# A change to a kernel

A Trainium2 kernel in raw Bass. Each change is traced through the code before it is run; then its result is given, and at the end why.

## The inputs

From the reference program:

~~~python
kernel_name = 'mk_vit_tower_postln_d4_tok_img256_r4_822c09'
~~~

The reference program's inputs, by name, type and shape:

~~~text
x: float32 [16, 3, 96, 96]
L0_tok_W: float32 [64, 768]
L0_tok_b: float32 [64]
L0_attn_ln_w: float32 [64]
L0_attn_ln_b: float32 [64]
L0_attn_Wu: float32 [64, 128]
L0_attn_bu: float32 [128]
L0_attn_Wv: float32 [64, 128]
L0_attn_bv: float32 [128]
L0_attn_Wbase: float32 [64, 128]
L0_attn_bbase: float32 [128]
L0_attn_q_w: float32 [1, 128]
L0_attn_q_b: float32 [1, 128]
L0_attn_k_w: float32 [1, 128]
L0_attn_k_b: float32 [1, 128]
L0_attn_w_rel: float32 [2047]
L0_attn_Wo: float32 [128, 64]
L0_attn_bo: float32 [64]
L0_ffn_gate_w: float32 [64, 8]
L0_ffn_gate_b: float32 [8]
L0_ffn_w1: float32 [8, 64, 256]
L0_ffn_b1: float32 [8, 256]
L0_ffn_w2: float32 [8, 256, 64]
L0_ffn_b2: float32 [8, 64]
L1_attn_nu_log: float32 [64]
L1_attn_theta_log: float32 [64]
L1_attn_gamma_log: float32 [64]
L1_attn_B_re: float32 [64, 64]
L1_attn_B_im: float32 [64, 64]
L1_attn_C_re: float32 [64, 64]
L1_attn_C_im: float32 [64, 64]
L1_ffn_router_w: float32 [8, 64]
L1_ffn_w1: float32 [8, 64, 64]
L1_ffn_b1: float32 [8, 64]
L1_ffn_w2: float32 [8, 64, 64]
L1_ffn_b2: float32 [8, 64]
L2_attn_Wq: float32 [64, 64]
L2_attn_Wk: float32 [64, 64]
L2_attn_Wv: float32 [64, 64]
L2_attn_Wo: float32 [64, 64]
L2_ffn_gamma: float32 [64]
L2_ffn_beta: float32 [64]
L2_ffn_Wr: float32 [64, 8]
L2_ffn_br: float32 [8]
L2_ffn_W1: float32 [8, 64, 128]
L2_ffn_b1: float32 [8, 128]
L2_ffn_W2: float32 [8, 128, 64]
L2_ffn_b2: float32 [8, 64]
L3_attn_W: float32 [64, 64]
L3_ffn_W1: float32 [64, 256]
L3_ffn_b1: float32 [256]
L3_ffn_Wg: float32 [256, 8]
L3_ffn_bg: float32 [8]
L3_ffn_Wd: float32 [8, 256, 64]
L3_ffn_bd: float32 [8, 64]
~~~

## The kernel

This version passes the check below. Parts that the changes do not touch are left out, as marked.

~~~python
from contextlib import ExitStack
import numpy as np
import concourse.bass as bass
from concourse import mybir
ALU = mybir.AluOpType
ACT = mybir.ActivationFunctionType
AX = mybir.AxisListType.X
F32 = mybir.dt.float32
BF16 = mybir.dt.bfloat16
I32 = mybir.dt.int32
P = 128
IMAGES, SIDE, PATCH, CHANNELS = 16, 96, 16, 3
POS = (SIDE // PATCH) ** 2
TOK = IMAGES * POS
D = 64
HALF = TOK // 2
TT, NT = 96, HALF // 96
PER = IMAGES // 2
IN_K = CHANNELS * PATCH * PATCH // P
E = 8
CAP = -(-5 * TOK // (4 * E))
MPE = 1024
HEADS, DH, TOP = 4, 16, 8
SPAD = 40
QT = 5
FT = 5
NEG = -1.0e30
EPS = 1e-5
FMAX = 3.4028234e38
PI = float(np.pi)
WIDTHS = [
# ... lines 32 to 45 left out
OFF = {}
# ... lines 47 to 50 left out
WCOLS = _at
GROUPS = {"tok": ("tok_w", "gamma_log"), "a0": ("bu", "bo_row"), "f0": ("gate_w", "w1_0"), "f0b": ("w2_0", "w2_0"),
          "cen": ("lru_c1", "b2_2"), "r1": ("lru_b1", "w1_1"), "r2": ("wq2", "w1_2"), "r3": ("W3", "Wd")}
CONST_WIDTHS = [("ident", P), ("ident2", P), ("centre", P), ("mean", 2), ("rope_c", POS), ("rope_s", POS), ("sign", 1),
                ("first", E)]
COFF = {}
# ... lines 57 to 60 left out
CCOLS = _at
BCONST_WIDTHS = [("ones_tri", 2 * TT), ("ident", P), ("id2", D), ("selk", QT * P)]
BOFF = {}
_at = 0
for _name, _w in BCONST_WIDTHS:
    BOFF[_name] = (_at, _at + _w)
    _at += _w
BCOLS = _at
SEL1, SEL2 = 2 * E * P, E * P
SEMS = """tok_w const bconst sels maskk patch0 patch1 patch2 patch3 patch4 patch5
w_a0 w_f0 w_f0b w_cen w_r1 w_r2 w_r3
rows_c wo_c cen_c rows_zero still topped replaced filled idrep
acc sq xc var sd rs bc hp xn
dve_step act_step pool_step
lru_exp lru_ang lru_sin lru_tab
proj_base proj_base_sw proj_v proj_u silu_base silu_v silu_u rope_in q_ready k_ready qk_done kern_ready ctx_done uc_ready
logits exp_in exp_out onehot counted comb_split comb_turned comb_t ctf_ready gates z_done act_out gated y_done
guard_read guarded
lru_u lru_w
k_done q_done v2_done q_hi q_parts k_parts k_bounce k_bcast v2_ready score_mm score_red exp2_in exp2_out
prob2 prob2_t prob2_copied ctx2_done ctx2_ready
# ... lines 82 to 84 left out
def tower(nc, patches, weights, consts, bconsts, sels, maskk, scratch, out):
    with ExitStack() as ctx:
        def sb(name, shape, dt=F32):
            return ctx.enter_context(nc.sbuf_tensor(name, shape, dt))
        S = {n: ctx.enter_context(nc.semaphore(n)) for n in SEMS}
        X = sb("patch_sb", [P, IN_K, TOK])
        WT = sb("weights_sb", [P, WCOLS])
        CT = sb("consts_sb", [P, CCOLS])
        BT = sb("bconsts_sb", [P, BCOLS], BF16)
        SL = sb("selectors", [P, SEL1 + SEL2], BF16)
        def w(name, rows=P, r0=0):
            a, b = OFF[name]
            return WT[r0:r0 + rows, a:b]
        def c(name, rows=P, r0=0):
            a, b = COFF[name]
            return CT[r0:r0 + rows, a:b]
        def cb(name, rows=P, r0=0):
            a, b = BOFF[name]
            return BT[r0:r0 + rows, a:b]
        HP = sb("h", [P, HALF])
        XN = sb("xn", [P, HALF])
        XC = sb("centred", [P, HALF])
        SQ = sb("squares", [P, HALF])
        SD = sb("std", [P, 4 * NT])
        RS = sb("rstd", [TT, 4 * NT])
        eps = sb("eps", [P, 2])
        ones = sb("ones", [1, HALF])
        csum = sb("row_sums", [P, 32])
        U, B1, B2 = (sb(n, [P, TOK]) for n in ("u_sb", "base_sb", "base_sw_sb"))
        V = sb("v_sb", [P, 8, P])
        QP, QS, KP, KS = (sb(n, [P, TOK]) for n in ("qp", "qs", "kp", "ks"))
        QF, KF = sb("q_rot", [P, TOK]), sb("k_rot", [P, TOK])
        ST, KT = sb("s_biased", [P, 8, POS]), sb("kernel_T", [P, 8, POS])
        UC = sb("u_ctx", [P, TOK])
        lg = sb("logits_sb", [P, 2 * NT, E])
        ex = sb("exp_sb", [P, 2 * NT, E])
        t8 = [sb(f"gate_tmp{i}", [P, 2 * NT, E]) for i in range(4)]
# ... lines 122 to 126 left out
        CTF = sb("combine_parts_T32", [P, HALF])
        idle_in = sb("idle_operand", [P, 512], BF16)
        RING, GRING = 8, 4
        HR = sb("hidden", [P, RING, 2, HALF])
        HG = sb("hidden_gated", [P, GRING, 2, HALF])
        RY = sb("guard_y", [P, HALF])
# ... lines 133 to 142 left out
        WC, WS = sb("lru_wc", [P, TOK]), sb("lru_ws", [P, TOK])
        QA = sb("q_parts12", [P, QT * P], BF16)
        QB = sb("q_part3_sel", [P, QT * P], BF16)
        q2b = sb("q2_tmp", [D, QT * P], BF16)
        qres = sb("q_rest", [P, QT * P])
        KB = sb("k_parts_img", [P, POS * D], BF16)
        k1f = sb("k_rest", [TT, NT * P])
        kp3 = sb("k_parts_tok", [TT, 3, NT * P], BF16)
        SC = sb("scores", [P, QT, HEADS, SPAD])
        REP = sb("scores_rest", [P, QT, HEADS, SPAD])
        PR = sb("probs", [P, QT, HEADS, 64])
        top = sb("top8", [P, QT, HEADS, 8])
        d20 = [sb(f"row_stat{i}", [P, QT * HEADS]) for i in range(2)]
        PT = sb("probs_T", [P, 2, QT * P])
        VB = sb("v_blockdiag", [P, 2, IMAGES, 2 * DH])
        CX = sb("ctx2_sb", [P, HALF])
        XT = sb("x3_T", [P, HALF])
# ... lines 160 to 162 left out
        ET = sb("probs3_T", [POS, 8, P])
        HB = sb("h_by_image", [POS, PER, P])
        HH = HR[:, 0:2, :, :].rearrange("p c h n -> p c (h n)")
        G3 = sb("gates3_T", [E, FT, P])
        YM = X[:, :, :].rearrange("p k t -> p (k t)")[:, 0:FT * E * D].rearrange("p (i e d) -> p i e d", e=E, d=D)
        YR = sb("y3_sum", [P, FT, D])
        R = sb("residual", [P, FT, D])
        stat = sb("ln_stat_sb", [P, FT, 6])
        mv = sb("ln_mean_var", [P, FT, 2])
        O = sb("out_sb", [P, FT, D])
        warm = sb("table_warm", [1, 32])
        PS = ctx.enter_context(nc.psum_tensor("ps", [P, 8, 512], F32))
        ZA, ZB, G, YB, MB = 0, 2, 4, 6, 7
        def two(bank, rows=P, r0=0):
            return PS[r0:r0 + rows, bank:bank + 2, 0:HALF]
        def flat2(bank, n, rows=P):
            return PS[0:rows, bank:bank + 2, :].rearrange("p b f -> p (b f)")[:, 0:n]
        def halves(ap):
            return ap.rearrange("p (h n) -> p h n", h=2)
        psY = PS[:, YB, 0:HALF]
        psVar = PS[0:TT, G, 0:2 * NT]
        psBC = PS[:, G + 1, 0:HALF]
        psBC2 = PS[:, G, 0:HALF]
        psL = PS[0:TT, MB, 0:2 * NT * E].rearrange("p (i e) -> p i e", e=E)
        psN = PS[0:TT, MB, 64:64 + 2 * NT * E].rearrange("p (i e) -> p i e", e=E)
        psCT = PS[0:6 * E, MB, 128:128 + HALF // 2].bitcast(BF16)
        def cols(t):
            return slice(t * TT, (t + 1) * TT)
        def rows(h):
            return slice(h * 64, h * 64 + 64)
        def img(b):
            return (b % 2) * 64, b // 2
        FFN = {0: (2 * E, lambda ch: ch // 2), 1: (E // 2, lambda ch: ch), 2: (E, lambda ch: ch)}
        BASE = {0: 0, 1: 2 * E, 2: 2 * E + E // 2}
        GBASE = {0: 0, 1: E, 2: E + E // 2}
        CHUNKS = 2 * E + E // 2 + E
        block = ctx.enter_context(nc.Block())
        @block.sync
        def _(sp):
            def load(group, sem):
                a, b = OFF[GROUPS[group][0]][0], OFF[GROUPS[group][1]][1]
                sp.dma_start(WT[:, a:b], weights[:, a:b]).then_inc(S[sem], 16)
            load("tok", "tok_w")
            for k in range(IN_K):
                sp.dma_start(X[:, k, :], patches[k]).then_inc(S[f"patch{k}"], 16)
            sp.dma_start(CT[:, :], consts).then_inc(S["const"], 16)
            load("a0", "w_a0")
            load("cen", "w_cen")
            load("f0", "w_f0")
            sp.dma_start(BT[:, :], bconsts).then_inc(S["bconst"], 16)
            sp.wait_ge(S["rows_zero"], 3)
            sp.dma_start(SL[0:6 * E, :], sels).then_inc(S["sels"], 16)
            load("f0b", "w_f0b")
            load("r1", "w_r1")
            sp.dma_start(KB[112:120, :], maskk).then_inc(S["maskk"], 16)
            for g in ("r2", "r3"):
                load(g, "w_" + g)
            for part in range(3):
                sp.wait_ge(S["k_parts"], part + 1)
                sp.dma_start(scratch[part].rearrange("(g p) e -> p g e", p=TT),
                             kp3[:, part, :].rearrange("p (g e) -> p g e", e=D)).then_inc(S["k_bounce"], 16)
            sp.wait_ge(S["k_bounce"], 3 * 16)
            sp.dma_start(KB[64:64 + 3 * IMAGES, :],
                         scratch.rearrange("a (b n) e -> (a b) (n e)", b=IMAGES)).then_inc(S["k_bcast"], 16)
            sp.wait_ge(S["hp"], 8 + FT)
            for i in range(4):
                at = (i // 2) * HALF + (i % 2) * P
                sp.dma_start(out[at:at + P, :], O[:, i, :]).then_inc(S["stored"], 16)
            for h in range(2):
                sp.dma_start(out[h * HALF + 2 * P:(h + 1) * HALF, :], O[32 * h:32 * h + 32, 4, :]).then_inc(S["stored"], 16)
            sp.wait_ge(S["stored"], 6 * 16)
        @block.gpsimd
        def _(pool):
            steps = [0]
            def link(ins):
                steps[0] += 1
                ins.then_inc(S["pool_step"], 1)
                pool.wait_ge(S["pool_step"], steps[0])
            def gates32(n):
                pool.wait_ge(S["comb_t"], n + 1)
                pool.tensor_copy(CTF[0:6 * E, :], CT3[0:6 * E, :]).then_inc(S["ctf_ready"], 1)
            fills = [(eps[:, 0:1], EPS), (eps[:, 1:2], EPS * EPS), (ones[:, :], 1.0), (SC[:, :, :, :], NEG), (PR[:, :, :, SPAD:64], 0.0), (VB[:, :, :, :], 0.0),
                     (warm[:, :], 0.0), (rr[:, :], 1.0),
                     (mv[:, :, :], 1.0)]
            for n, (t, value) in enumerate(fills):
                pool.memset(t, value).then_inc(S["filled"], 1)
            pool.wait_ge(S["filled"], len(fills))
            pool.wait_ge(S["lru_exp"], 2)
            link(pool.tensor_scalar(par[:, 4:5], par[:, 2:3], 1.0 / (2 * PI), None, ALU.mult))
            link(pool.tensor_copy(kint[:, :], par[:, 4:5]))
            link(pool.tensor_copy(par[:, 7:8], kint[:, :]))
            hi = float(np.float32(6.28125))
            link(pool.tensor_scalar(par[:, 4:5], par[:, 7:8], -hi, par[:, 2:3], ALU.mult, ALU.add))
            link(pool.tensor_scalar(par[:, 4:5], par[:, 7:8], -(2 * PI - hi), par[:, 4:5], ALU.mult, ALU.add))
            pool.tensor_scalar(par[:, 4:5], par[:, 4:5], 3.1415925, -3.1415925, ALU.min, ALU.max)\
                .then_inc(S["lru_ang"], 1)
            link(pool.memset(ck[:, 0:1], 1.0))
            link(pool.memset(sk[:, 0:1], 0.0))
            link(pool.memset(rr[:, 0:TOK:POS], 0.0))
            pool.wait_ge(S["bconst"], 16)
            pool.tensor_copy(KB[0:64, :].rearrange("p (s e) -> p s e", s=POS),
                             cb("id2", 64).unsqueeze(1).to_broadcast([64, POS, D])).then_inc(S["idrep"], 1)
            pool.wait_ge(S["idrep"], 1)
            pool.tensor_copy(QB[64:120, :], cb("selk", 56, 64)).then_inc(S["idrep"], 1)
            pool.wait_ge(S["idrep"], 2)
            gates32(0)
            pool.wait_ge(S["lru_sin"], 2)
            link(pool.tensor_scalar(rr[:, :], rr[:, :], par[:, 1:2], None, ALU.mult))
            link(pool.tensor_copy(sk[:, 1:2], par[:, 5:6]))
            link(pool.tensor_scalar(tt1[:, 0:1], par[:, 6:7], par[:, 6:7], -2.0, ALU.mult, ALU.mult))
            link(pool.tensor_scalar(ck[:, 1:2], tt1[:, 0:1], 1.0, None, ALU.add))
            known = 1
            while known < POS - 1:
                n = min(known, POS - 1 - known)
                cz, sz = ck[:, known:known + 1], sk[:, known:known + 1]
                cj, sj = ck[:, 1:n + 1], sk[:, 1:n + 1]
                new = slice(known + 1, known + n + 1)
                link(pool.tensor_scalar(tt1[:, 0:n], sj, sz, None, ALU.mult))
                link(pool.tensor_scalar(tt2[:, 0:n], sj, cz, None, ALU.mult))
                link(pool.tensor_scalar(ck[:, new], cj, cz, None, ALU.mult))
                link(pool.tensor_scalar(sk[:, new], cj, sz, None, ALU.mult))
                link(pool.tensor_tensor(ck[:, new], ck[:, new], tt1[:, 0:n], ALU.subtract))
                link(pool.tensor_tensor(sk[:, new], sk[:, new], tt2[:, 0:n], ALU.add))
                known += n
            pool.tensor_scalar(Cin[:, :], ck[:, :], par[:, 3:4], None, ALU.mult).then_inc(S["lru_tab"], 1)
            pool.tensor_scalar(Sin[:, :], sk[:, :], par[:, 3:4], c("sign"), ALU.mult, ALU.mult).then_inc(S["lru_tab"], 1)
            pool.tensor_scalar(Cout[:, :], ck[:, :], c("sign"), None, ALU.mult).then_inc(S["lru_tab"], 1)
            pool.tensor_scalar(Sout[:, :], sk[:, :], -1.0, None, ALU.mult).then_inc(S["lru_tab"], 1)
            gates32(1)
            gates32(2)
        @block.tensor
        def _(pe):
            mm = pe.matmul
            def idle(n, bank):
                for _ in range(n):
                    mm(PS[:, bank, :], idle_in[:, 0:P], idle_in[:, :], start=True, stop=True)
            def variance(k):
                idle(1, ZA)
                pe.wait_ge(S["sq"], k + 1)
                for t in range(NT):
                    last = mm(psVar[:, 2 * t:2 * t + 2], SQ[:, cols(t)], c("mean"), start=True, stop=True)
                last.then_inc(S["var"], 1)
            def broadcast(dst, at):
                for t in range(NT):
                    for h in range(2):
                        last = mm(dst[rows(h), cols(t)], RS[:, at + 2 * t + h:at + 2 * t + h + 1].to_broadcast([TT, D]),
                                  c("ident", TT)[:, 0:TT], start=True, stop=True)
                last.then_inc(S["bc"], 1)
            def spread(k):
                idle(2, ZA)
                pe.wait_ge(S["rs"], k + 1)
                broadcast(psBC, 0)
                idle(2, ZA)
            def residual(name, stop=False):
                mm(psY, c(name), HP[:, :], start=True, stop=stop, skip_group_check=True)
            def logits(n, src, weight):
                for t in range(NT):
                    last = mm(PS[0:TT, MB, 2 * E * t:2 * E * (t + 1)], src[:, cols(t)], w(weight), start=True, stop=True)
                last.then_inc(S["logits"], 1)
            def ffn(n, src):
                chunks, gate_of = FFN[n]
                w1 = w(f"w1_{n}").rearrange("p (c f) -> p c f", f=P)
                w2 = w(f"w2_{n}").rearrange("p (c d) -> p c d", d=D)
                sel = (SL[:, 0:SEL1] if n != 1 else SL[:, SEL1:SEL1 + SEL2]).rearrange("p (g h f) -> p g h f", h=2, f=P)
                def up(ch):
                    z = ZA if ch % 2 == 0 else ZB
                    if ch >= 2:
                        pe.wait_ge(S["act_out"], BASE[n] + ch - 1)
                    for h in range(2):
                        last = mm(PS[:, z + h, 0:HALF], w1[rows(h), ch, :], src[rows(h), :], start=True, stop=True)
                    last.then_inc(S["z_done"], 1)
                def gate(g, before):
                    for h in range(2):
                        if before > 0:
                            pe.wait_ge(S["gated"], 2 * (BASE[n] + before - 1) + h + 1)
                        mm(PS[:, G + h, 0:HALF], sel[:, g, h, :], CT3[:, :], start=True, stop=True)\
                            .then_inc(S["gates"], 1)
                def down(ch):
                    pe.wait_ge(S["gated"], 2 * (BASE[n] + ch) + 2)
                    for h in range(2):
                        last = mm(PS[rows(h), YB, 0:HALF], w2[:, ch, :], HG[:, ch % GRING, h, :],
                                  start=False, stop=(ch == chunks - 1), skip_group_check=True)
                    last.then_inc(S["y_done"], 1)
# ... lines 346 to 348 left out
                if n == 0:
# ... lines 350 to 353 left out
                    for k in range(2 * NT - 1):
                        later = 2 * NT - 1 - k
                        last = mm(psN[:, k + 1:2 * NT, :], tri[:, 0, :],
                                  ohb[:, k, :].unsqueeze(1).to_broadcast([TT, later, E]),
                                  start=False, stop=(later == 1), skip_group_check=True)
                    last.then_inc(S["counted"], 1)
                for ch in range(early[0], early[1]):
                    up(ch)
                idle(2, G)
                pe.wait_ge(S["comb_split"], n + 1)
                for t in range(NT):
                    last = pe.transpose(psCT[:, cols(t)], comb3[:, 2 * t:2 * t + 2, :].rearrange("p i e -> p (i e)"),
                                        cb("ident", TT)[:, 0:TT])
                last.then_inc(S["comb_turned"], 1)
                if n == 1:
                    residual("ident2")
                if n == 2:
                    residual("ident")
                pe.wait_ge(S["comb_t"], n + 1)
                pe.wait_ge(S["sels"], 16)
                for ch in range(chunks):
                    if ch == 0 or gate_of(ch) != gate_of(ch - 1):
                        gate(gate_of(ch), ch)
                    if ch == 0:
                        pe.wait_ge(S["ctf_ready"], n + 1)
                        mm(psY, w(f"b2_{n}"), CTF[:, :], start=(n == 0), stop=False, skip_group_check=True)
                    if ch > 0:
                        down(ch - 1)
                    if early[1] + ch < chunks:
                        up(early[1] + ch)
                down(chunks - 1)
            pe.wait_ge(S["still"], 1)
            pe.wait_ge(S["rows_c"], 2)
            pe.wait_ge(S["filled"], 3)
            mm(psY, w("tok_b_row", 1), ones[0:1, :], start=True, stop=False, skip_group_check=True)
            tokw = w("tok_w").rearrange("p (k d) -> p k d", k=IN_K)
            for k in range(IN_K):
                pe.wait_ge(S[f"patch{k}"], 16)
                for h in range(2):
                    last = mm(PS[rows(h), YB, 0:HALF], tokw[:, k, :], X[:, k, h * HALF:(h + 1) * HALF],
                              start=False, stop=(k == IN_K - 1), skip_group_check=True)
            last.then_inc(S["acc"], 1)
            for j in range(2):
# ... lines 397 to 435 left out
            pe.wait_ge(S["silu_u"], 1)
            pe.wait_ge(S["wo_c"], 1)
            pe.wait_ge(S["hp"], 1)
            residual("ident")
            mm(psY, w("bo_row", 1), ones[0:1, :], start=False, stop=False, skip_group_check=True)
            pe.wait_ge(S["uc_ready"], 1)
            for h in range(2):
                last = mm(PS[rows(h), YB, 0:HALF], w("Wo"), UC[:, h * HALF:(h + 1) * HALF],
                          start=False, stop=True, skip_group_check=True)
            last.then_inc(S["acc"], 1)
            variance(1)
            pe.wait_ge(S["xc"], 2)
            pe.wait_ge(S["w_f0"], 16)
            logits(0, XC, "gate_w")
            spread(1)
            pe.wait_ge(S["w_f0b"], 16)
            pe.wait_ge(S["hp"], 2)
            ffn(0, HP)
            pe.wait_ge(S["guard_read"], 1)
            residual("ident")
            pe.wait_ge(S["guarded"], 1)
            mm(psY, c("centre"), RY[:, :], start=False, stop=True, skip_group_check=True).then_inc(S["acc"], 1)
            variance(2)
            spread(2)
            pe.wait_ge(S["w_r1"], 16)
            pe.wait_ge(S["hp"], 3)
            for bank, name in ((ZA, "lru_b1"), (ZB, "lru_b2")):
                for h in range(2):
                    last = mm(PS[:, bank + h, 0:HALF], w(name)[rows(h), :], HP[rows(h), :], start=True, stop=True)
                last.then_inc(S["lru_u"], 1)
            pe.wait_ge(S["cen_c"], 1)
            residual("ident")
            idle(9, MB)
            for which, (name, src) in enumerate((("lru_c1", WC), ("lru_c2", WS))):
                pe.wait_ge(S["lru_w"], which + 1)
                for h in range(2):
                    last = mm(PS[rows(h), YB, 0:HALF], w(name), src[:, h * HALF:(h + 1) * HALF],
                              start=False, stop=(which == 1), skip_group_check=True)
            last.then_inc(S["acc"], 1)
            variance(3)
            pe.wait_ge(S["xc"], 4)
            logits(1, XC, "router_w")
            spread(3)
            pe.wait_ge(S["hp"], 4)
            ffn(1, HP)
            variance(4)
            spread(4)
            pe.wait_ge(S["w_r2"], 16)
            pe.wait_ge(S["hp"], 5)
            for t in range(NT):
                last = mm(PS[0:TT, ZA, t * P:(t + 1) * P], HP[:, cols(t)], w("wk"), start=True, stop=True)
            last.then_inc(S["k_done"], 1)
            for h in range(2):
                last = mm(PS[:, ZB + h, 0:HALF], w("wq2")[rows(h), :],
                          HP[rows(h), :].rearrange("p (b n) -> p n b", n=POS), start=True, stop=True)
            last.then_inc(S["q_done"], 1)
            for b8 in range(PER):
                for hp in range(2):
                    for h in range(2):
                        last = mm(PS[hp * 64:hp * 64 + POS, G + h, b8 * 32:(b8 + 1) * 32],
                                  HP[rows(h), b8 * POS:(b8 + 1) * POS],
                                  w("wv2")[rows(h), hp * 32:(hp + 1) * 32], start=True, stop=True)
            last.then_inc(S["v2_done"], 1)
            residual("ident")
            idle(8, MB)
            pe.wait_ge(S["q_parts"], 3)
            idle(4, MB)
            pe.wait_ge(S["idrep"], 2)
            pe.wait_ge(S["maskk"], 16)
            pe.wait_ge(S["k_bcast"], 16)
            n = 0
            for j in range(QT):
                for g in range(j + 1):
                    keys = min(8, POS - 8 * g)
                    if n >= 4:
                        pe.wait_ge(S["score_red"], n - 3)
                    k2 = 120 if g == j else 112
                    mm(PS[:, n % 4, 0:keys * D].rearrange("p (s e) -> p s e", e=D), QA[:, j * P:(j + 1) * P],
                       cb("id2").unsqueeze(1).to_broadcast([P, keys, D]), start=True, stop=False)
                    mm(PS[:, n % 4, 0:keys * D], QB[0:k2, j * P:(j + 1) * P],
                       KB[0:k2, g * 8 * D:(g * 8 + keys) * D], start=False, stop=True).then_inc(S["score_mm"], 1)
                    n += 1
            pe.wait_ge(S["score_red"], n)
            idle(7, MB)
            pe.wait_ge(S["topped"], QT * HEADS)
            idle(7, MB)
            pe.wait_ge(S["replaced"], QT * HEADS)
            idle(7, MB)
            pe.wait_ge(S["exp2_in"], 1)
# ... lines 525 to 536 left out
            for b8 in range(PER):
                for pair in range(2):
                    for h in range(2):
                        src = PT[:, pair, :].rearrange("p (j h n b) -> p h b j n", j=QT, h=2, b=8)
                        last = mm(PS[h * 64 + pair * 32:h * 64 + pair * 32 + 32, MB, b8 * SPAD:(b8 + 1) * SPAD]
                                  .rearrange("p (j n) -> p j n", j=QT),
                                  VB[:, pair, h * PER + b8, :], src[:, h, b8], start=True, stop=True)
            last.then_inc(S["ctx2_done"], 1)
            idle(2, ZA)
            pe.wait_ge(S["ctx2_ready"], 1)
            mm(psY, w("wo2"), CX[:, :], start=False, stop=True, skip_group_check=True).then_inc(S["acc"], 1)
            variance(5)
            pe.wait_ge(S["rs"], 6)
            broadcast(psBC2, 2 * NT)
            spread(5)
            pe.wait_ge(S["xn"], 2)
            logits(2, XN, "Wr")
            pe.wait_ge(S["hp"], 6)
            ffn(2, XN)
            variance(6)
            spread(6)
            pe.wait_ge(S["w_r3"], 16)
            pe.wait_ge(S["hp"], 7)
            mm(PS[:, ZB, 0:HALF], w("W3"), HP[:, :], start=True, stop=True).then_inc(S["x3_done"], 1)
            for b8 in range(PER):
                last = pe.transpose(PS[0:POS, G + b8 // 4, (b8 % 4) * P:(b8 % 4 + 1) * P],
                                    HP[:, b8 * POS:(b8 + 1) * POS], c("ident"))
            last.then_inc(S["h3_t"], 1)
            residual("ident")
            pe.wait_ge(S["x3_ready"], 1)
            for b8 in range(PER):
# ... lines 568 to 589 left out
            spread(7)
            pe.wait_ge(S["hp"], 8)
            w13 = w("w1_3").rearrange("p (c f) -> p c f", c=2)
            for ch in range(2):
# ... lines 594 to 597 left out
            def tok3(i, ch):
                return HH[:, ch, i * P:min(TOK, (i + 1) * P)]
            def n3(i):
                return P if i < 4 else 64
# ... lines 602 to 609 left out
            for i in range(FT):
                for ch in range(2):
                    last = mm(PS[0:n3(i), MB, i * E:(i + 1) * E], tok3(i, ch), w("Wg")[:, ch * E:(ch + 1) * E],
                              start=(ch == 0), stop=(ch == 1))
            last.then_inc(S["logits"], 1)
            wd = w("Wd").rearrange("p (c f) -> p c f", c=2)
            for i in range(FT):
# ... lines 617 to 632 left out
        def _(act):
            steps = [0]
            def link(ins):
                steps[0] += 1
                ins.then_inc(S["act_step"], 1)
                act.wait_ge(S["act_step"], steps[0])
            def square(k, sem, count):
                act.wait_ge(S[sem], count)
                act.activation(SQ[:, :], psY, ACT.Square).then_inc(S["sq"], 1)
                act.wait_ge(S["var"], k + 1)
                if k == 5:
                    act.activation(SD[0:TT, 2 * NT:4 * NT], psVar, ACT.Sqrt, bias=eps[0:TT, 1:2], scale=1.0 + EPS)\
                       .then_inc(S["sd"], 1)
                act.activation(SD[0:TT, 0:2 * NT], psVar, ACT.Sqrt, bias=eps[0:TT, 0:1]).then_inc(S["sd"], 1)
            tables = [0]
            def table(func):
                tables[0] += 1
                act.activation(warm[:, tables[0]:tables[0] + 1], warm[:, 0:1], func)
            def hidden(n, func, chunk):
                for ch in chunk:
                    at = BASE[n] + ch
                    act.wait_ge(S["z_done"], at + 1)
                    if at >= RING:
                        act.wait_ge(S["gated"], 2 * (at - RING) + 2)
                    act.activation(HR[:, at % RING, :, :], two(ZA if ch % 2 == 0 else ZB), func,
                                   bias=w(f"b1_{n}")[:, ch:ch + 1]).then_inc(S["act_out"], 1)
# ... lines 659 to 665 left out
            act.activation(par[:, 6:7], par[:, 4:5], ACT.Sin, scale=0.5).then_inc(S["lru_sin"], 1)
            act.wait_ge(S["filled"], 9)
            table(ACT.Sqrt)
            square(0, "acc", 1)
            table(ACT.Silu)
            act.wait_ge(S["w_a0"], 16)
            act.wait_ge(S["proj_base"], 1)
            act.activation(halves(B1[:, :]), two(ZA), ACT.Silu, bias=w("bbase")).then_inc(S["silu_base"], 1)
            act.wait_ge(S["proj_base_sw"], 1)
            act.activation(halves(B2[:, :]), two(G), ACT.Silu, bias=w("bbase_sw")).then_inc(S["silu_base"], 1)
# ... lines 676 to 719 left out
            table(ACT.Gelu)
            act.wait_ge(S["w_r2"], 16)
            hidden(2, ACT.Gelu, range(1))
            act.wait_ge(S["exp_in"], 3)
# ... lines 724 to 754 left out
            act.wait_ge(S["g3_turned"], 2)
            act.activation(G3[:, 4, 0:64], PS[0:E, MB, 0:64], ACT.Copy).then_inc(S["g3_ready"], 1)
            act.wait_ge(S["ln_aggr"], FT)
            act.activation(SD[:, 0:FT], mv[:, :, 1], ACT.Sqrt, bias=eps[:, 0:1]).then_inc(S["sd"], 1)
        @block.vector
        def _(dve):
            steps = [0]
            def step(ins):
                steps[0] += 1
                ins.then_inc(S["dve_step"], 1)
            def sync():
                dve.wait_ge(S["dve_step"], steps[0])
            def link(ins):
                step(ins)
                sync()
            def centre_rows(a, parts, groups, sem):
                x = WT[0:parts, a:a + groups * D].rearrange("p (g d) -> p g d", d=D)
                link(dve.tensor_reduce(csum[0:parts, 0:groups], x, AX, ALU.add))
                sums = csum[0:parts, 0:groups].unsqueeze(2).to_broadcast([parts, groups, D])
                dve.scalar_tensor_tensor(x, sums, -1.0 / D, x, ALU.mult, ALU.add).then_inc(S[sem], 1)
            def variance(k):
                dve.wait_ge(S["sq"], k + 1)
                dve.tensor_copy(XC[:, :], psY).then_inc(S["xc"], 1)
                dve.wait_ge(S["sd"], k + 1 if k < 5 else k + 2)
                n = 4 * NT if k == 5 else 2 * NT
                dve.reciprocal(RS[:, 0:n], SD[0:TT, 0:n]).then_inc(S["rs"], 1)
            def normalise(k, dst, sem):
                dve.wait_ge(S["bc"], k + 1 if k < 5 else k + 2)
                dve.tensor_tensor(dst, XC[:, :], psBC, ALU.mult).then_inc(S[sem], 1)
            def col(x, p, n):
                return x[0:p, 0:n].unsqueeze(2).to_broadcast([p, n, E])
            def t_(x, p, n):
                return x[0:p, 0:n, :]
            def top_first(dst, score, best, tmp, mxi, p, n):
                link(dve.tensor_tensor(t_(tmp, p, n), t_(score, p, n), col(best, p, n), ALU.is_equal))
                link(dve.tensor_tensor(t_(tmp, p, n), t_(tmp, p, n),
                                       c("first", p).unsqueeze(1).to_broadcast([p, n, E]), ALU.mult))
                link(dve.tensor_reduce(mxi[0:p, 0:n], t_(tmp, p, n), AX, ALU.max))
                link(dve.tensor_tensor(t_(dst, p, n), t_(tmp, p, n), col(mxi, p, n), ALU.is_equal))
            def split_gates(n):
                link(dve.tensor_copy(comb3[:, :, 0:E], comb[0:TT, :, :]))
                link(dve.tensor_tensor(t8[1][0:TT, :, :], comb[0:TT, :, :], comb3[:, :, 0:E], ALU.subtract))
                link(dve.tensor_copy(comb3[:, :, E:2 * E], t8[1][0:TT, :, :]))
                dve.tensor_tensor(comb3[:, :, 2 * E:3 * E], t8[1][0:TT, :, :], comb3[:, :, E:2 * E],
                                  ALU.subtract).then_inc(S["comb_split"], 1)
                dve.wait_ge(S["comb_turned"], n + 1)
                dve.tensor_copy(CT3[0:6 * E, :], psCT).then_inc(S["comb_t"], 1)
            def top2(n):
                p, k = TT, 2 * NT
                link(dve.tensor_reduce(m6[0][0:p, :], lg[0:p, :, :], AX, ALU.max))
                top_first(t8[2], lg, m6[0], t8[1], m6[3], p, k)
                link(dve.scalar_tensor_tensor(lg[0:p, :, :], t8[2][0:p, :, :], NEG, lg[0:p, :, :], ALU.mult, ALU.add))
                link(dve.tensor_reduce(m6[4][0:p, :], lg[0:p, :, :], AX, ALU.max))
                dve.tensor_tensor(m6[1][0:p, :], m6[4][0:p, :], m6[0][0:p, :], ALU.subtract).then_inc(S["exp_in"], 1)
                top_first(t8[3], lg, m6[4], t8[1], m6[3], p, k)
                dve.wait_ge(S["exp_out"], n + 1)
                step(dve.tensor_scalar(m6[3][0:p, :], m6[2][0:p, :], 0.5, 0.5, ALU.mult, ALU.add))
                link(dve.tensor_scalar(m6[5][0:p, :], m6[2][0:p, :], -0.5, 0.5, ALU.mult, ALU.add))
                step(dve.tensor_tensor(t8[3][0:p, :, :], t8[3][0:p, :, :], col(m6[3], p, k), ALU.mult))
                link(dve.tensor_tensor(t8[2][0:p, :, :], t8[2][0:p, :, :], col(m6[5], p, k), ALU.mult))
                link(dve.tensor_tensor(comb[0:p, :, :], t8[2][0:p, :, :], t8[3][0:p, :, :], ALU.add))
                split_gates(n)
            def gate_hidden(n):
                chunks, gate_of = FFN[n]
                for ch in range(chunks):
                    at = BASE[n] + ch
                    dve.wait_ge(S["act_out"], at + 1)
                    if at >= GRING:
                        dve.wait_ge(S["y_done"], at - GRING + 1)
                    for h in range(2):
                        dve.wait_ge(S["gates"], 2 * (GBASE[n] + gate_of(ch)) + h + 1)
                        dve.tensor_tensor(HG[:, at % GRING, h, :], HR[:, at % RING, h, :], PS[:, G + h, 0:HALF], ALU.mult)\
                           .then_inc(S["gated"], 1)
            dve.memset(idle_in[:, :], 0.0).then_inc(S["still"], 1)
            dve.memset(SL[:, :], 0.0).then_inc(S["rows_zero"], 1)
            dve.memset(CT3[:, :], 0.0).then_inc(S["rows_zero"], 1)
            dve.memset(CTF[:, :], 0.0).then_inc(S["rows_zero"], 1)
            dve.wait_ge(S["tok_w"], 16)
            centre_rows(OFF["tok_w"][0], P, IN_K, "rows_c")
            dve.wait_ge(S["rows_c"], 1)
            centre_rows(OFF["tok_b_row"][0], 1, 2, "rows_c")
            variance(0)
            dve.wait_ge(S["xc"], 1)
            step(dve.tensor_copy(HP[:, :], XC[:, :]))
            normalise(0, QF[:, 0:HALF], "hp")
            dve.wait_ge(S["hp"], 1)
            dve.tensor_scalar(XN[:, :], QF[:, 0:HALF], w("ln_w"), w("ln_b"), ALU.mult, ALU.add).then_inc(S["xn"], 1)
            dve.wait_ge(S["w_a0"], 16)
            centre_rows(OFF["Wo"][0], P, 1, "dve_step")
            steps[0] += 1
            sync()
            centre_rows(OFF["bo_row"][0], 1, 2, "wo_c")
            dve.wait_ge(S["wo_c"], 1)
            dve.wait_ge(S["w_cen"], 16)
            centre_rows(OFF["lru_c1"][0], P, (OFF["b2_2"][1] - OFF["lru_c1"][0]) // D, "cen_c")
            tab_c = c("rope_c").unsqueeze(1).to_broadcast([P, IMAGES, POS])
            tab_s = c("rope_s").unsqueeze(1).to_broadcast([P, IMAGES, POS])
            def imgs(x):
                return x[:, :].rearrange("p (b n) -> p b n", b=IMAGES)
            def parity(x):
                return x[:, :].rearrange("p (q a n) -> p a q n", a=2, n=POS)
# ... lines 856 to 858 left out
            link(dve.tensor_tensor(imgs(QS), imgs(QS), tab_s, ALU.mult))
            dve.tensor_tensor(QF[:, :], QP[:, :], QS[:, :], ALU.add).then_inc(S["q_ready"], 1)
            dve.wait_ge(S["rope_in"], 3)
            step(dve.tensor_tensor(imgs(KP), imgs(KP), tab_c, ALU.mult))
            dve.wait_ge(S["rope_in"], 4)
            link(dve.tensor_tensor(imgs(KS), imgs(KS), tab_s, ALU.mult))
            dve.tensor_tensor(KF[:, :], KP[:, :], KS[:, :], ALU.add).then_inc(S["k_ready"], 1)
            dve.wait_ge(S["qk_done"], 1)
            s8 = PS[:, ZA, 0:8 * POS].rearrange("p (q m) -> p q m", q=8)
# ... lines 868 to 875 left out
            def router(n, scaled):
                p, k = TT, 2 * NT
                dve.wait_ge(S["logits"], n + 1)
                if scaled is not None:
                    dve.wait_ge(S["rs"], scaled + 1)
                    link(dve.tensor_tensor(lg[0:p, :, :], psL, col(RS, p, k), ALU.mult))
                if n == 0:
                    link(dve.tensor_tensor(lg[0:p, :, :], lg[0:p, :, :],
                                           w("gb0", p).unsqueeze(1).to_broadcast([p, k, E]), ALU.add))
                if n == 2:
                    link(dve.tensor_tensor(lg[0:p, :, :], psL,
                                           w("br", p).unsqueeze(1).to_broadcast([p, k, E]), ALU.add))
            def in_order(x):
                return x.rearrange("p (h t) e -> p h t e", h=2)
            def by_tile(x):
                return x.rearrange("p (t h) e -> p h t e", h=2)
            variance(1)
            router(0, 1)
            link(dve.tensor_reduce(m6[0][0:TT, :], lg[0:TT, :, :], AX, ALU.max))
            dve.tensor_tensor(t8[0][0:TT, :, :], lg[0:TT, :, :], col(m6[0], TT, 2 * NT), ALU.subtract)\
               .then_inc(S["exp_in"], 1)
            normalise(1, HP[:, :], "hp")
            top_first(t8[2], lg, m6[0], t8[1], m6[1], TT, 2 * NT)
            dve.tensor_copy(in_order(ohb[:, :, :]), by_tile(t8[2][0:TT, :, :])).then_inc(S["onehot"], 1)
            dve.wait_ge(S["exp_out"], 1)
            link(dve.tensor_reduce(m6[2][0:TT, :], ex[0:TT, :, :], AX, ALU.add))
            link(dve.reciprocal(m6[3][0:TT, :], m6[2][0:TT, :]))
            link(dve.tensor_tensor(comb[0:TT, :, :], t8[2][0:TT, :, :], col(m6[3], TT, 2 * NT), ALU.mult))
# ... lines 904 to 908 left out
            dve.wait_ge(S["y_done"], 2 * E)
            dve.tensor_copy(RY[:, :], psY).then_inc(S["guard_read"], 1)
            dve.wait_ge(S["guard_read"], 1)
            step(dve.tensor_scalar(np_[:, :], RY[:, :], FMAX, 1.0e4, ALU.is_gt, ALU.mult))
# ... lines 913 to 920 left out
            def by_image(ap):
                return ap[:, :].rearrange("p (h b n) -> p h b n", h=2, b=8)
            def over_images(tab):
                return tab[:, :].unsqueeze(1).unsqueeze(1).to_broadcast([P, 2, 8, POS])
# ... lines 925 to 933 left out
            router(1, 3)
            normalise(3, HP[:, :], "hp")
            top2(1)
            gate_hidden(1)
            variance(4)
            normalise(4, HP[:, :], "hp")
            dve.wait_ge(S["k_done"], 1)
            psK = PS[0:TT, ZA, 0:NT * P].rearrange("p (t h e) -> p h t e", t=NT, h=2)
            def by_half(x):
                return x.rearrange("p (h t e) -> p h t e", h=2, t=NT)
            dve.tensor_copy(by_half(kp3[:, 0, :]), psK).then_inc(S["k_parts"], 1)
            dve.wait_ge(S["k_parts"], 1)
            link(dve.tensor_tensor(by_half(k1f[:, :]), psK, by_half(kp3[:, 0, :]), ALU.subtract))
            dve.tensor_copy(kp3[:, 1, :], k1f[:, :]).then_inc(S["k_parts"], 1)
            dve.wait_ge(S["k_parts"], 2)
            dve.tensor_tensor(kp3[:, 2, :], k1f[:, :], kp3[:, 1, :], ALU.subtract).then_inc(S["k_parts"], 1)
            def slots(x, r0=0, n=P):
                return x[r0:r0 + n, :].rearrange("p (j h r) -> p h j r", j=QT, h=2)
            dve.wait_ge(S["q_done"], 1)
            psQ = PS[:, ZB:ZB + 2, 0:320].rearrange("p h (j r) -> p h j r", j=QT)
            dve.tensor_copy(slots(QA), psQ).then_inc(S["q_hi"], 1)
            dve.wait_ge(S["q_hi"], 1)
            link(dve.tensor_tensor(slots(qres), psQ, slots(QA), ALU.subtract))
            dve.tensor_copy(QA[64:128, :], qres[64:128, :]).then_inc(S["q_parts"], 1)
            dve.wait_ge(S["q_parts"], 1)
            dve.tensor_copy(q2b[:, :], qres[0:64, :]).then_inc(S["q_parts"], 1)
            dve.wait_ge(S["q_parts"], 2)
            dve.tensor_tensor(QB[0:64, :], qres[0:64, :], q2b[:, :], ALU.subtract).then_inc(S["q_parts"], 1)
            n = 0
            for j in range(QT):
                for g in range(j + 1):
                    keys = min(8, POS - 8 * g)
                    dve.wait_ge(S["score_mm"], n + 1)
                    dve.tensor_reduce(SC[:, j, :, 8 * g:8 * g + keys].rearrange("p h s -> p s h"),
                                      PS[:, n % 4, 0:keys * D].rearrange("p (s h d) -> p s h d", h=HEADS, d=DH),
                                      AX, ALU.max).then_inc(S["score_red"], 1)
                    n += 1
            dve.wait_ge(S["score_red"], n)
            for j in range(QT):
                for h in range(HEADS):
                    dve.max(top[:, j, h, :], SC[:, j, h, :]).then_inc(S["topped"], 1)
            dve.wait_ge(S["topped"], QT * HEADS)
            for j in range(QT):
                for h in range(HEADS):
                    dve.match_replace(REP[:, j, h, :], top[:, j, h, :], SC[:, j, h, :], 3 * NEG)\
                        .then_inc(S["replaced"], 1)
            dve.wait_ge(S["replaced"], QT * HEADS)
            sc20 = SC[:, :, :, :].rearrange("p j h s -> p (j h) s")
            rep20 = REP[:, :, :, :].rearrange("p j h s -> p (j h) s")
            pr20 = PR[:, :, :, 0:SPAD].rearrange("p j h s -> p (j h) s")
            def row20(x):
                return x.unsqueeze(2).to_broadcast([P, QT * HEADS, SPAD])
# ... lines 986 to 989 left out
            link(dve.tensor_tensor(pr20, sc20, rep20, ALU.mult))
            link(dve.tensor_reduce(d20[0][:, :], pr20, AX, ALU.add))
            link(dve.reciprocal(d20[1][:, :], d20[0][:, :]))
            dve.tensor_tensor(pr20, pr20, row20(d20[1][:, :]), ALU.mult).then_inc(S["prob2"], 1)
            dve.wait_ge(S["prob2_t"], 1)
            dve.tensor_copy(PT[:, 0, :], flat2(ZA, QT * P)).then_inc(S["prob2_copied"], 1)
            variance(5)
            dve.wait_ge(S["bc"], 6)
            link(dve.tensor_tensor(XN[:, :], XC[:, :], psBC2, ALU.mult))
            dve.tensor_scalar(XN[:, :], XN[:, :], w("gam2"), w("bet2"), ALU.mult, ALU.add).then_inc(S["xn"], 1)
            normalise(5, HP[:, :], "hp")
            router(2, None)
            top2(2)
            gate_hidden(2)
            variance(6)
            normalise(6, HP[:, :], "hp")
            dve.wait_ge(S["s3_done"], 1)
            s3 = PS[:, ZA:ZA + 2, 0:4 * POS].rearrange("p h (q m) -> p h q m", q=4)
            def row3(x):
                return x[:, :].rearrange("p (h q) -> p h q", h=2).unsqueeze(3).to_broadcast([P, 2, 4, POS])
            def by3(x):
                return x[:, :, :].rearrange("p (h q) m -> p h q m", h=2)
# ... lines 1012 to 1018 left out
            normalise(7, HP[:, :], "hp")
            dve.wait_ge(S["logits"], 4)
            psL3 = PS[:, MB, 0:FT * E].rearrange("p (i e) -> p i e", e=E)
            link(dve.tensor_tensor(lg[:, 0:FT, :], psL3, w("bg").unsqueeze(1).to_broadcast([P, FT, E]), ALU.add))
            link(dve.tensor_reduce(m6[0][:, 0:FT], lg[:, 0:FT, :], AX, ALU.max))
            dve.tensor_tensor(t8[0][:, 0:FT, :], lg[:, 0:FT, :], col(m6[0], P, FT), ALU.subtract).then_inc(S["exp_in"], 1)
            top_first(t8[2], lg, m6[0], t8[1], m6[1], P, FT)
            dve.wait_ge(S["exp_out"], 4)
# ... lines 1027 to 1050 left out
            for i in range(FT):
                p = P if i < 4 else 64
                dve.tensor_scalar(O[0:p, i, :], R[0:p, i, :], mv[0:p, i, 0:1], m6[5][0:p, i:i + 1],
                                  ALU.subtract, ALU.mult).then_inc(S["hp"], 1)
def _constants():
    cst = np.zeros((P, CCOLS), np.float32)
    bcs = np.zeros((P, BCOLS), np.float32)
    def put(dst, off, name, a, r0=0):
        s, e = off[name]
        dst[r0:r0 + a.shape[0], s:e] = a.reshape(a.shape[0], -1)
# ... lines 1061 to 1071 left out
    put(cst, COFF, "first", np.tile(E - np.arange(E), (P, 1)))
# ... lines 1073 to 1078 left out
    put(bcs, BOFF, "selk", np.tile((np.arange(IMAGES)[:, None] == image) & real, (3, 1)).astype(np.float32), 64)
# ... lines 1080 to 1091 left out
def _pack(i):
    pk = np.zeros((P, WCOLS), np.float32)
    def put(name, a, r0=0):
        s, e = OFF[name]
        pk[r0:r0 + a.shape[0], s:e] = a.reshape(a.shape[0], -1)
    def col(name, a):
        put(name, a.reshape(-1, 1))
    def both(name, a):
        put(name, a)
        put(name, a, 64)
    def diag(name, a):
        r, n = a.shape
        s, e = OFF[name]
        pk[0:r, s:s + n] = a
        pk[r:2 * r, s + n:e] = a
    def over(name, a):
        put(name, np.tile(a.reshape(1, -1), (P, 1)))
    def swap(a):
        return np.concatenate([a[..., 64:], a[..., :64]], -1)
    put("tok_w", i["L0_tok_W"].T.reshape(IN_K, P, D).transpose(1, 0, 2))
    put("tok_b_row", np.tile(i["L0_tok_b"], 2).reshape(1, -1))
# ... lines 1113 to 1131 left out
    put("bo_row", np.tile(i["L0_attn_bo"], 2).reshape(1, -1))
    def parts(name, b2):
        diag(name, np.tile(b2, (3, 1)))
# ... lines 1135 to 1148 left out
    br, bi = i["L1_attn_B_re"].T, i["L1_attn_B_im"].T
# ... lines 1150 to 1171 left out
def kernel(**inputs):
# ... lines 1173 to 1187 left out
    args = [nc.dram_tensor(n, a.shape, mybir.dt.from_np(a.dtype), kind="ExternalInput").ap()
            for n, a in arrays.items()]
    scratch = nc.dram_tensor("k_scratch", (3, TOK, D), BF16, kind="Internal").ap()
    out = nc.dram_tensor("out_0", (TOK, D), F32, kind="ExternalOutput").ap()
# ... lines 1192 to 1195 left out
~~~

## The check

Each version is built for the chip and then run in the instruction-level simulator with its race detector on. The run must end, and the outputs must be finite and agree with the reference within bounds. A version can fail by a data race, a semaphore race, a deadlock, NaN or inf, wrong values, a read of memory that it has not written, or a refusal by the build. The simulator fills memory that was never written with NaN and refuses most reads of bytes that still belong to an earlier tile.

## Change 1, to the kernel above

~~~diff
--- before.py
+++ after.py
@@ -69,7 +69,7 @@
 SEL1, SEL2 = 2 * E * P, E * P
 SEMS = """tok_w const bconst sels maskk patch0 patch1 patch2 patch3 patch4 patch5
 w_a0 w_f0 w_f0b w_cen w_r1 w_r2 w_r3
-rows_c wo_c cen_c rows_zero still topped replaced filled idrep
+rows_c wo_c cen_c wr_gam wr_bet_mm wr_bet rows_zero still topped replaced filled idrep
 acc sq xc var sd rs bc hp xn
 dve_step act_step pool_step
 lru_exp lru_ang lru_sin lru_tab
@@ -106,6 +106,7 @@
         XC = sb("centred", [P, HALF])
         SQ = sb("squares", [P, HALF])
         SD = sb("std", [P, 4 * NT])
+        WRG, BRC = sb("router2_gamma", [P, 2 * E]), sb("router2_bias", [TT, E])
         RS = sb("rstd", [TT, 4 * NT])
         eps = sb("eps", [P, 2])
         ones = sb("ones", [1, HALF])
@@ -289,6 +290,8 @@
             pool.tensor_scalar(Cout[:, :], ck[:, :], c("sign"), None, ALU.mult).then_inc(S["lru_tab"], 1)
             pool.tensor_scalar(Sout[:, :], sk[:, :], -1.0, None, ALU.mult).then_inc(S["lru_tab"], 1)
             gates32(1)
+            pool.wait_ge(S["w_r2"], 16)
+            pool.tensor_scalar(WRG[:, :], w("Wr"), w("gam2"), None, ALU.mult).then_inc(S["wr_gam"], 1)
             gates32(2)
         @block.tensor
         def _(pe):
@@ -317,7 +320,7 @@
                 mm(psY, c(name), HP[:, :], start=True, stop=stop, skip_group_check=True)
             def logits(n, src, weight):
                 for t in range(NT):
-                    last = mm(PS[0:TT, MB, 2 * E * t:2 * E * (t + 1)], src[:, cols(t)], w(weight), start=True, stop=True)
+                    last = mm(PS[0:TT, MB, 2 * E * t:2 * E * (t + 1)], src[:, cols(t)], weight, start=True, stop=True)
                 last.then_inc(S["logits"], 1)
             def ffn(n, src):
                 chunks, gate_of = FFN[n]
@@ -367,8 +370,6 @@
                 last.then_inc(S["comb_turned"], 1)
                 if n == 1:
                     residual("ident2")
-                if n == 2:
-                    residual("ident")
                 pe.wait_ge(S["comb_t"], n + 1)
                 pe.wait_ge(S["sels"], 16)
                 for ch in range(chunks):
@@ -376,7 +377,10 @@
                         gate(gate_of(ch), ch)
                     if ch == 0:
                         pe.wait_ge(S["ctf_ready"], n + 1)
-                        mm(psY, w(f"b2_{n}"), CTF[:, :], start=(n == 0), stop=False, skip_group_check=True)
+                        mm(psY, w(f"b2_{n}"), CTF[:, :], start=(n != 1), stop=False, skip_group_check=True)
+                    if n == 2 and ch == 2:
+                        pe.wait_ge(S["hp"], 6)
+                        mm(psY, c("ident"), HP[:, :], start=False, stop=False, skip_group_check=True)
                     if ch > 0:
                         down(ch - 1)
                     if early[1] + ch < chunks:
@@ -446,7 +450,7 @@
             variance(1)
             pe.wait_ge(S["xc"], 2)
             pe.wait_ge(S["w_f0"], 16)
-            logits(0, XC, "gate_w")
+            logits(0, XC, w("gate_w"))
             spread(1)
             pe.wait_ge(S["w_f0b"], 16)
             pe.wait_ge(S["hp"], 2)
@@ -474,7 +478,7 @@
             last.then_inc(S["acc"], 1)
             variance(3)
             pe.wait_ge(S["xc"], 4)
-            logits(1, XC, "router_w")
+            logits(1, XC, w("router_w"))
             spread(3)
             pe.wait_ge(S["hp"], 4)
             ffn(1, HP)
@@ -497,8 +501,11 @@
                                   w("wv2")[rows(h), hp * 32:(hp + 1) * 32], start=True, stop=True)
             last.then_inc(S["v2_done"], 1)
             residual("ident")
-            idle(8, MB)
+            mm(PS[0:TT, MB, 0:E], w("bet2", 64).to_broadcast([64, TT]), w("Wr", 64)[:, 0:E], start=True, stop=True)\
+                .then_inc(S["wr_bet_mm"], 1)
+            idle(8, ZA + 1)
             pe.wait_ge(S["q_parts"], 3)
+            pe.wait_ge(S["wr_bet"], 1)
             idle(4, MB)
             pe.wait_ge(S["idrep"], 2)
             pe.wait_ge(S["maskk"], 16)
@@ -546,12 +553,15 @@
             pe.wait_ge(S["ctx2_ready"], 1)
             mm(psY, w("wo2"), CX[:, :], start=False, stop=True, skip_group_check=True).then_inc(S["acc"], 1)
             variance(5)
+            pe.wait_ge(S["wr_gam"], 1)
+            pe.wait_ge(S["xc"], 6)
+            logits(2, XC, WRG[:, :])
+            idle(1, ZA)
             pe.wait_ge(S["rs"], 6)
             broadcast(psBC2, 2 * NT)
-            spread(5)
+            broadcast(psBC, 0)
+            idle(2, ZA)
             pe.wait_ge(S["xn"], 2)
-            logits(2, XN, "Wr")
-            pe.wait_ge(S["hp"], 6)
             ffn(2, XN)
             variance(6)
             spread(6)
@@ -797,6 +807,8 @@
                 link(dve.tensor_copy(comb3[:, :, E:2 * E], t8[1][0:TT, :, :]))
                 dve.tensor_tensor(comb3[:, :, 2 * E:3 * E], t8[1][0:TT, :, :], comb3[:, :, E:2 * E],
                                   ALU.subtract).then_inc(S["comb_split"], 1)
+                if n == 2:
+                    normalise(5, HP[:, :], "hp")
                 dve.wait_ge(S["comb_turned"], n + 1)
                 dve.tensor_copy(CT3[0:6 * E, :], psCT).then_inc(S["comb_t"], 1)
             def top2(n):
@@ -883,8 +895,10 @@
                     link(dve.tensor_tensor(lg[0:p, :, :], lg[0:p, :, :],
                                            w("gb0", p).unsqueeze(1).to_broadcast([p, k, E]), ALU.add))
                 if n == 2:
-                    link(dve.tensor_tensor(lg[0:p, :, :], psL,
-                                           w("br", p).unsqueeze(1).to_broadcast([p, k, E]), ALU.add))
+                    link(dve.tensor_tensor(lg[0:p, :, :], psL, RS[:, 2 * NT:4 * NT].unsqueeze(2).to_broadcast([p, k, E]),
+                                           ALU.mult))
+                    link(dve.tensor_tensor(lg[0:p, :, :], lg[0:p, :, :],
+                                           BRC[:, :].unsqueeze(1).to_broadcast([p, k, E]), ALU.add))
             def in_order(x):
                 return x.rearrange("p (h t) e -> p h t e", h=2)
             def by_tile(x):
@@ -959,6 +973,8 @@
             dve.tensor_copy(q2b[:, :], qres[0:64, :]).then_inc(S["q_parts"], 1)
             dve.wait_ge(S["q_parts"], 2)
             dve.tensor_tensor(QB[0:64, :], qres[0:64, :], q2b[:, :], ALU.subtract).then_inc(S["q_parts"], 1)
+            dve.wait_ge(S["wr_bet_mm"], 1)
+            dve.tensor_tensor(BRC[:, :], PS[0:TT, MB, 0:E], w("br", TT), ALU.add).then_inc(S["wr_bet"], 1)
             n = 0
             for j in range(QT):
                 for g in range(j + 1):
@@ -997,7 +1013,6 @@
             dve.wait_ge(S["bc"], 6)
             link(dve.tensor_tensor(XN[:, :], XC[:, :], psBC2, ALU.mult))
             dve.tensor_scalar(XN[:, :], XN[:, :], w("gam2"), w("bet2"), ALU.mult, ALU.add).then_inc(S["xn"], 1)
-            normalise(5, HP[:, :], "hp")
             router(2, None)
             top2(2)
             gate_hidden(2)
~~~

### Trace

1. Hunks in order.
 - SEMS gains `wr_gam`, `wr_bet_mm`, `wr_bet`.
 - New SBUF: `WRG` [128,16] F32 and `BRC` [96,8] F32, 96 bytes a partition together.
 - Pool, between `gates32(1)` and `gates32(2)`: waits `w_r2`, writes `WRG` = Wr * gam2.
 - `logits` takes an AP; three callers follow.
 - `ffn(2)`: the opening `residual("ident")` goes, the `b2_2` matmul starts the psY group, and an identity matmul on HP comes at ch 2 behind `hp` 6.
 - PE, attention-2 stage: a matmul into MB columns 0:8, idles moved to bank 1, a wait on `wr_bet`.
 - PE after `variance(5)`: logits on XC earlier; `spread(5)` opened up; `hp` 6 wait gone before `ffn(2)`.
 - DVE: `normalise(5)` moves into `split_gates(2)`; router 2 scales by RS and adds BRC; BRC is made before the scores.

2. Sizes: TOK = 576, HALF = 288, NT = 3, TT = 96, E = 8. 96 bytes of SBUF growth is small, and three more semaphores leave the visible list under the 256 on the core, of which some are reserved.

3. Is WRG built from loaded bytes? Pool waits `w_r2` >= 16. WIDTHS is left out, so the group of `Wr`, `gam2`, `bet2`, `br` is not printed. The passing code reads all of them before PE waits `w_r3`, so they likely do not lie in r3. An earlier group would reach Pool through `comb_t` 2, which follows PE's waits on the earlier groups. Pool only touches SBUF, with a [128,1] fp32 scalar, which is an operand form used in its other instructions. SP issues the r2 load before any wait on `k_parts`, so Pool cannot block there. `gates32(2)` only comes later, when `comb_t` reaches 3.

4. The bias matmul: `w("bet2", 64).to_broadcast([64, TT])` is [64,96] stationary, and `w("Wr", 64)[:, 0:E]` is [64,8] moving; the output is [96,8], one bank. K = 64 on both sides, starting at partition 0. The step-0 stationary form is the one `broadcast` uses. `_pack` is partly left out, but logits need Wr as [128,16] with output columns 2E*t + h*E, so a block diagonal is what the two halves imply; rows 0:64 and columns 0:8 are then the matrix itself.

5. Who else holds MB then? psL and psN of layer 1 were read before `comb_split` 2, and psCT before `comb_t` 2, which PE waited for in `ffn(1)`. DVE waits `wr_bet_mm` 1, then reads MB; PE's next MB write is `idle(4, MB)` behind `wr_bet` 1. In between PE writes only bank 1 through `idle(8, ZA + 1)`. psK uses columns 0:384 of bank 0, psQ banks 2 and 3, v2 banks 4 and 5. Bank 1 last held layer 1's z, read by ACT before `gated` and so before the last `down`. No conflict.

6. Could those waits lock? PE issues the bias matmul before waiting `q_parts` 3; DVE gives `q_parts` 3, then waits `wr_bet_mm`, then gives `wr_bet`. SP's bounce depends on `k_parts` alone. The chain moves forward.

7. Logits of layer 2. PE passes `variance(5)`, waits `wr_gam` 1 and `xc` 6. `xc` rises once per `variance(k)`, so 6 is exactly k = 5. MB last held the ctx2 results; PE waited `ctx2_ready` before wo2, so that read is over. DVE reads psL at `logits` 3; until `comb_split` 3 PE's printed writes go to banks 0 to 5 only. Lines 346 to 348 are left out, but they stood between logits and that read before as well, since `ffn(2)` followed the logits already.

8. Broadcast counts. psVar sits in bank G; `rs` 6 follows both ACT reads (DVE waits `sd` 7). The first broadcast gives `bc` 6 into bank G, the second `bc` 7 into G+1. DVE waits 6 for psBC2 and 7 for psBC. The lost wait inside `spread(5)` repeated the `rs` 6 wait just above. Counts agree.

9. Suspicion: with the `hp` 6 wait gone, can PE overwrite psBC (bank 5) before `normalise(5)` reads it? After `xn` 2 PE does early `up`s in banks 0 to 3, and `idle(2, G)` writes bank 4 alone; psBC2 was consumed before `xn` 2. The transposes go to MB. The first write of bank 5 is `gate(0, 0)`, h = 1, which has no `gated` wait, but stands after `pe.wait_ge(S["comb_t"], n + 1)`, value 3. On DVE, `normalise(5)` is issued before the psCT copy that gives `comb_t` 3. Does that completion cover the multiply? The Trainium skill's PSUM page calls VectorE's queue strict FIFO and says engine-attached updates fire on completion; its VectorE page adds that the next op does not start until the pipe empties except where it is not held. The copy moreover waits for `comb_turned` 3 from PE, which comes after `comb_split`, though not after the multiply. The unchanged k = 4 path leans on the same order: XC's copy is covered only by the later reciprocal's `rs`, then `bc`, before DVE reads XC. So bank 5 is ordered.

10. HP's writer moved later. The last earlier PE read of HP is the `residual("ident")` ahead of the scores, long before `acc` 6. New reader: ch 2 waits `hp` 6. That increment comes from `normalise(5)`, placed before DVE's wait for `comb_turned`, and PE needs `comb_t` 3 anyway, so the wait is already met. Only n == 2 takes the new line in `split_gates`, so `hp` keeps its numbering: 6 here, 7 in `normalise(6)`. XC stays intact until `variance(6)`.

11. psY group: `start=(n != 1)` is True for n = 0 as before and True for n = 2. For n = 2 it is the first psY write after `acc` 6; ACT's square and DVE's copy are both past through `xc` 6. It writes 128 partitions by 288 columns, so the bits are set on all of them. Then `down(0)` at ch 1, identity at ch 2, `down(1)`, and so on to `down(7)` with stop. Every one adds, and the sum is unchanged except in order. n = 1 still begins with `residual("ident2")`.

12. ACT side: `hidden(2, ACT.Gelu, range(1))` needs `z_done` from `up(0)`, which needs `xn` 2, given before router 2. `exp_in` 3 then follows. No cycle. At ch = 2 `gate` waits `gated` 2*(20+1)+h+1 = 43, 44; DVE gives these from `act_out` 22 and old `y_done` values, without needing the identity matmul.

13. Router arithmetic. XN = XC*r2*gam2 + bet2, hence logits = r2*(XC·(gam2*Wr)) + (bet2·Wr + br). r2 per token is RS columns 6:12; index 2t+h matches logits column group 2t+h. Shapes [96,6,8] agree in both new ops, with one PSUM input only. The two are linked. BRC, written by DVE, reached PE through `wr_bet` and returns in later PE increments. RS is covered by `bc` 6. The difference is fp32 rounding, which could flip a pick only at a near tie.

14. Weighing: no fault was found. The riskiest access is the gate write into bank 5 after psBC's read moved; `pe.wait_ge(S["comb_t"], n + 1)` closes it, with DVE's in-order completion. What remains is a routing near tie or something in the left-out lines. The forecast is a pass.

Verdict before the run: it passes the check (chance of passing: 88 in 100).

### Result

The version passed the check. It also gave the right result on a Trainium2 chip.

## Why change 1 passed

A near version failed with a data race:

~~~text
PsumBankConflict: PSUM bank conflict (core 0): PE WRITE(ps) and the earlier DVE READ(ps) both use PSUM bank 0, partitions 0-31, and nothing orders them: the earlier instruction is DVE instruction #136 and engine PE is only synchronized with DVE instructions through #134.
Prior Instruction I-1587 : DVE TensorTensor wait:S[k_parts]>=1 out=[dt.float32@k_rest_set:[[384, 96], [1, 384]]] in=[dt.float32@ps_set:[[4096, 96], [64, 2], [128, 3], [1, 64]], dt.bfloat16@k_parts_tok_set:[[1152, 96], [1, 384]]] op=AluOpType.subtract  update:S[dve_step]++1
[cut]
~~~

From that version to this one:

~~~diff
--- before.py
+++ after.py
@@ -504,5 +504,5 @@
             mm(PS[0:TT, MB, 0:E], w("bet2", 64).to_broadcast([64, TT]), w("Wr", 64)[:, 0:E], start=True, stop=True)\
                 .then_inc(S["wr_bet_mm"], 1)
-            idle(8, ZA)
+            idle(8, ZA + 1)
             pe.wait_ge(S["q_parts"], 3)
             pe.wait_ge(S["wr_bet"], 1)
@@ -962,6 +962,4 @@
             dve.wait_ge(S["k_parts"], 2)
             dve.tensor_tensor(kp3[:, 2, :], k1f[:, :], kp3[:, 1, :], ALU.subtract).then_inc(S["k_parts"], 1)
-            dve.wait_ge(S["wr_bet_mm"], 1)
-            dve.tensor_tensor(BRC[:, :], PS[0:TT, MB, 0:E], w("br", TT), ALU.add).then_inc(S["wr_bet"], 1)
             def slots(x, r0=0, n=P):
                 return x[r0:r0 + n, :].rearrange("p (j h r) -> p h j r", j=QT, h=2)
@@ -976,4 +974,6 @@
             dve.wait_ge(S["q_parts"], 2)
             dve.tensor_tensor(QB[0:64, :], qres[0:64, :], q2b[:, :], ALU.subtract).then_inc(S["q_parts"], 1)
+            dve.wait_ge(S["wr_bet_mm"], 1)
+            dve.tensor_tensor(BRC[:, :], PS[0:TT, MB, 0:E], w("br", TT), ALU.add).then_inc(S["wr_bet"], 1)
             n = 0
             for j in range(QT):
~~~

The most fragile place is PE's idle run right after the bias matmul. `idle(8, MB)` would write the bank holding the result DVE has yet to read, so the run had to move, and this version writes bank 1: `idle(8, ZA + 1)`. `psK` is `NT * P` = 384 fp32 columns, all in bank 0. The scores reach bank 0 only after `pe.wait_ge(S["q_parts"], 3)`, which follows both DVE reads of `psK`. The next MB write, `idle(4, MB)`, stands behind `wr_bet` 1, given by the BRC add that reads MB.

The near version had `idle(8, ZA)`, before the `q_parts` wait. The message names a PE write of bank 0 and the earlier DVE subtract into `k_rest_set`, which is the `k1f` line reading `psK`. It is instruction #136, and PE was ordered only through #134. Printing `ZA + 1` removes that pair. Moving the BRC add does not order it, because PE waits for `wr_bet` only after the eight idles.

The deciding rule is in the message and in the Trainium skill's PSUM page: two engines on one bank and quadrant need an order. The base kernel was protected by `idle(8, MB)`, a bank apart from `psK`.

The trace in hindsight. The forecast was right. Step 5 decided it: it placed the idles in bank 1, `psK` in bank 0, and MB behind `wr_bet`.

Steps 10 and 11 say "long before `acc` 6" and "the first psY write after `acc` 6". The printed increments make the wo2 matmul the fifth: token, Wo, centre, lru, wo2, since `ffn(1)` ends on `y_done`. Neither conclusion depends on it.

Step 5 says "psL and psN of layer 1", but the printed psN write stands under `if n == 0:`, so it belongs to layer 0.

Steps 3, 4, 7 and 9 rested partly on left-out weight layout, packing or `ffn` lines. The pass settles the near-tie doubt for these inputs, and the chip run gave the right result too.

To carry over. When filler matmuls move to another PSUM bank to spare a new result, list the reads of that bank still pending on other engines at that point, and check whether the wait that covers them stands before or after the filler.
